# A change to a kernel

A Trainium2 kernel in raw Bass. Each change is traced through the code before it is run; then its result is given, and at the end why.

## The inputs

The reference program's inputs, by name, type and shape:

~~~text
L0_attn_hidden_states: float32 [1, 1024, 256]
L0_attn_ln1_w: float32 [256]
L0_attn_W_in: float32 [256, 770]
L0_attn_conv_w: float32 [4, 512]
L0_attn_conv_b: float32 [512]
L0_attn_dt_bias: float32 [2]
L0_attn_A_log: float32 [2]
L0_attn_D: float32 [2]
L0_attn_norm_w: float32 [256]
L0_attn_W_out: float32 [256, 256]
L0_attn_ln2_w: float32 [256]
L0_attn_w1: float32 [256, 1024]
L0_attn_w3: float32 [256, 1024]
L0_attn_w2: float32 [1024, 256]
L0_ffn_factors: float32 [8, 256, 256]
L0_ffn_bias: float32 [256]
L1_attn_W_Q: float32 [32, 256, 64]
L1_attn_W_K: float32 [8, 256, 64]
L1_attn_W_V: float32 [8, 256, 64]
L1_attn_W_O: float32 [8, 64, 256]
L1_ffn_gate_w: float32 [8, 256]
L1_ffn_w1: float32 [8, 704, 256]
L1_ffn_w3: float32 [8, 704, 256]
L1_ffn_w2: float32 [8, 256, 704]
~~~

## The kernel

This version passes the check below. Parts that the changes do not touch are left out, as marked.

~~~python
from contextlib import ExitStack
import numpy as np
import concourse.bass as bass
from concourse import mybir
F32 = mybir.dt.float32
F32R = mybir.dt.float32r
BF16 = mybir.dt.bfloat16
I32 = mybir.dt.int32
U32 = mybir.dt.uint32
ALU = mybir.AluOpType
ACT = mybir.ActivationFunctionType
AX_X = mybir.AxisListType.X
P = 128
T = 1024
TT = T // P
D = 256
KD = D // P
GT = 4
GROUPS = TT // GT
GW = GT * P
EPS = 1e-5
H_SSD = 2
N_IN = 770
CONV_BLOCKS = 4
TAPS = 4
FF = 1024
FB = FF // P
RANK = 8
HEADS = 8
DH = 64
QH = 32 // HEADS
QKV = HEADS * DH
QB = QKV // P
E = 8
I = 704
IH = I // 2
IB = (I + P - 1) // P
ILAST = I - (IB - 1) * P
TOP = 2
TILES_MAX = TOP * T // P + E - 1
SLOT_TILES = E * TT + 1
SLOT_W = D + 4
MASK = -1.0e30
C_LN1, C_NORM, C_LN2, C_CONVW, C_CONVB, C_DTB, C_ALOG, C_D = 0, 2, 4, 6, 22, 26, 28, 30
N_SMALL = 32
C_IDENT, C_LE, C_GT, C_LT, C_ONES, C_NEGS, C_NEGA, C_IOTA = 0, 128, 256, 384, 512, 640, 768, 896
C_TOKEN = C_IOTA + 24
N_CONST = C_TOKEN + TT + 1
def build(nc, x_in, small_in, const_in, w_in, w_out, f_w13, f_w2, factors, ffn_bias, wq, wk, wv, wo,
          gate, m_w1, m_w3, m_w2, m_w2t, out):
    slots_in = nc.dram_tensor("expert_in", [SLOT_TILES * P, SLOT_W], F32, kind="Internal").ap()
    with ExitStack() as ctx:
        def sb(name, cols, dt=F32):
            return ctx.enter_context(nc.sbuf_tensor(name, [P, cols], dt))
        def sem(name):
            return ctx.enter_context(nc.semaphore(name))
        def view(tensor, start, *dims):
            n = int(np.prod(dims))
            a = tensor[:, start:start + n]
            if len(dims) == 2:
                return a.rearrange("p (a b) -> p a b", a=dims[0])
            if len(dims) == 3:
                return a.rearrange("p (a b c) -> p a b c", a=dims[0], b=dims[1])
            return a
        def overlay(name, below, cols):
            with ExitStack() as scope:
                if below:
                    scope.enter_context(nc.sbuf_tensor(name + "_below", [P, below], F32))
                return scope.enter_context(nc.sbuf_tensor(name, [P, cols], F32R))
        K_AT = 2 * E * KD * I - HEADS * T
        k_hi = view(overlay("k_hi", K_AT, HEADS * T), 0, HEADS, T)
        FAC_AT = -(-KD * N_IN // 8) * 8
        WQ_AT = FAC_AT + RANK * KD * D
        qkv_w = [view(overlay(name, below, 3 * KD * QKV), 0, 3, KD * QKV)
                 for name, below in (("qkv_w_hi", WQ_AT + KD * QKV), ("qkv_w_lo", FAC_AT + KD * D))]
        hT_lo = view(overlay("hT_lo", WQ_AT + QH * KD * QKV + KD * T, KD * T), 0, KD, T)
        A_AT = WQ_AT + QH * KD * QKV + 2 * KD * T
        ffn_a = [view(overlay(name, A_AT + i * FB * GW, FB * GW), 0, FB, GW) for i, name in enumerate(("ffn_a_hi", "ffn_a_lo"))]
        early = sb("early", 2 * E * KD * I)
        k_lo = view(overlay("k_lo", QB * T, QB * T), 0, QB, T)
        fw13_split = [view(overlay(name, below, 2 * KD * FF), 0, 2 * KD, FF)
                      for name, below in (("ffn_w_hi", E * IB * D - 2 * KD * FF), ("ffn_w_lo", 0))]
        fw2_split = [view(overlay(name, below, FB * D), 0, FB, D)
                     for name, below in (("ffn_w2_hi", 2 * KD * FF + FB * D), ("ffn_w2_lo", 2 * KD * FF))]
        mid = sb("mid", E * IB * D)
        at = 0
        win_sb = view(early, at, KD, N_IN); at += FAC_AT
        fac_sb = view(early, at, RANK, KD * D); at += RANK * KD * D
        wq_sb = view(early, at, QH, KD * QKV); at += QH * KD * QKV
        zs = view(early, at, KD, T); kv_at = at; at += KD * T
        yg = view(early, at, KD, T); at += KD * T
        xpad = view(early, at, CONV_BLOCKS, T + TAPS - 1)
        at += CONV_BLOCKS * (T + TAPS - 1)
        cv = view(early, at, CONV_BLOCKS, T)
        at += CONV_BLOCKS * T
        assert at <= 2 * E * KD * I
# ... lines 97 to 99 left out
        ew1 = view(early, 0, E, KD * I)
        ew3 = view(early, E * KD * I, E, KD * I)
        at = 0
        fw13 = mid[:, at:at + 2 * KD * FF].rearrange("p (w k n) -> p w k n", w=2, k=KD); at += 2 * KD * FF
# ... lines 104 to 113 left out
        assert at <= E * IB * D
        qT = view(mid, 0, QB, T)
        v_sb = view(mid, 2 * QB * T, TT, QKV)
        ew2 = view(mid, 0, E, IB * D)
        q_split = view(overlay("q_split", 5120, HEADS * P), 0, HEADS, P)
        work = sb("work", 7 * 1024)
        wo_sb = view(work, 6144, QB, D)
        sgate = [view(work, 0, GW), view(work, GW, GW)]
        at = 0
# ... lines 123 to 128 left out
        cst = sb("cst", N_CONST)
        ident, le_m, gt_m, lt_m, ones = (cst[:, c:c + P] for c in (C_IDENT, C_LE, C_GT, C_LT, C_ONES))
        iota = cst[:, C_IOTA:C_IOTA + 24]
        small = sb("small", N_SMALL)
# ... lines 133 to 174 left out
        with nc.sbuf_tensor("rows", [P, 2 * TT * D + KD * T + TT * SLOT_W], F32) as rows_t:
# ... lines 176 to 189 left out
        ps = ctx.enter_context(nc.psum_tensor("ps", [P, 8, 512], F32))
# ... lines 191 to 196 left out
        s_e13, s_e2 = sem("expert_w13_loaded"), sem("expert_w2_loaded")
# ... lines 198 to 218 left out
        s_xb, s_mx, s_x2 = sem("x_plus_bias"), sem("mixing"), sem("x2")
        s_qkv, s_qa, s_qd = sem("qkv"), sem("qkv_scalar"), sem("qkv_vector")
        s_qhi, s_qs = sem("q_hi"), sem("q_split")
        s_sc, s_max, s_pr, s_pt, s_pT, s_pv = (sem(n) for n in (
            "scores", "row_max", "exponentials", "probs_transposed", "pT", "attended"))
# ... lines 224 to 243 left out
        FILLS = GROUPS * 12
        W_PARTS = ((0, 0), (1, 0), (0, 1))
        PARTS = ((0, 0), (0, 1), (1, 0))
        def is_k(q):
            return 4 <= q % 12 < 8
        def scalar_fills(q):
            return sum(is_k(i) or i % 2 == 0 for i in range(q + 1))
        def vector_fills(q):
            return sum(is_k(i) or i % 2 == 1 for i in range(q + 1))
        def qv_dst(q):
            g, j = divmod(q, 12)
            if j < 4:
                return qT[:, j, g * GW:(g + 1) * GW], float(DH) ** -0.5
            return v_sb[:, g * GT + j - 8, :], 1.0
        def k_parts(q):
            g, j = divmod(q, 12)
            c = slice(g * GW, (g + 1) * GW)
            for h in range(2):
                half, other = slice(h * DH, (h + 1) * DH), slice((1 - h) * DH, (2 - h) * DH)
                n = 2 * (j - 4) + h
                yield half, k_hi[half, n, c], k_hi[other, n, c], k_lo[half, j - 4, c]
        block = ctx.enter_context(nc.Block())
        PH_MIX, PH_FFN, PH_FAC, PH_ATT, PH_MOE = range(5)
        NORMS = [(PH_MIX, 0), (PH_MIX, 1), (PH_FFN, 0), (PH_FFN, 1), (PH_FAC, 0), (PH_ATT, 0), (PH_FAC, 1), (PH_ATT, 1)]
        def norms_to(ph, g):
            return NORMS.index((ph, g)) + 1
        def mixer_bank(t):
            return ps[:, 3 + t // 2, (t % 2) * D:(t % 2 + 1) * D]
        def mixing_bank(t):
            at = (t % 2) * D
            return ps[:, 2 + t // 2 if t < GT else (t - GT) // 2, at:at + D]
        IN_FILLS = [(g, fb) for g in range(GROUPS) for fb in range(2, 6)] + [(g, fb) for g in range(GROUPS)
                                                                            for fb in range(2)]
        LAST = TILES_MAX - 1
        @block.sync
        def _(sp):
            xv = x_in.rearrange("(t p) d -> p t d", p=P)
            for g in range(GROUPS):
                sp.dma_start(x[:, g * GT:(g + 1) * GT, :], xv[:, g * GT:(g + 1) * GT, :]).then_inc(s_x[g], 16)
            sp.dma_start(win_sb, w_in.rearrange("(k p) n -> p k n", p=P)).then_inc(s_win, 16)
            sp.dma_start(wout_sb, w_out.rearrange("(k p) n -> p k n", p=P)).then_inc(s_mixw, 16)
            sp.dma_start(fac_sb, factors).then_inc(s_fac, 16)
            sp.dma_start(wq_sb, wq).then_inc(s_wq, 16)
            sp.dma_start(fw13, f_w13).then_inc(s_ffnw, 16)
            sp.dma_start(fw2, f_w2.rearrange("(f p) n -> p f n", p=P)).then_inc(s_ffnw, 16)
            sp.dma_start(bias_sb[:, :], ffn_bias).then_inc(s_gate, 16)
            sp.dma_start(gate_sb, gate).then_inc(s_gate, 16)
            sp.wait_ge(s_pad, 1)
            for e in range(E):
                sp.dma_start(slots_in[e * T:(e + 1) * T, :].rearrange("(t p) w -> p t w", p=P),
                             pad[:, :].unsqueeze(1).broadcast_to([P, TT, SLOT_W])).then_inc(s_padded, 16)
            sp.dma_start(slots_in[E * T:, :], pad[:, :]).then_inc(s_padded, 16)
            sp.wait_ge(s_r2, TT)
            for dst, w in zip(qkv_src[1:], (wk, wv)):
                sp.dma_start(dst, w.rearrange("p k n -> p (k n)")).then_inc(s_kv, 16)
            sp.wait_ge(s_x1, TT)
            sp.dma_start(wo_sb, wo.rearrange("(c p) n -> p c n", p=P)).then_inc(s_wo, 16)
            sp.wait_ge(s_qa, scalar_fills(FILLS - 1))
            sp.wait_ge(s_qd, vector_fills(FILLS - 1))
            early_w3 = (K_AT - E * KD * I) // (KD * I)
            for e in range(E):
                sp.dma_start(ew1[:, e], m_w1[:, e]).then_inc(s_e13, 16)
            for e in range(early_w3):
                sp.dma_start(ew3[:, e], m_w3[:, e]).then_inc(s_e13, 16)
            sp.dma_start(out[T:, :], pad[:, 0:D]).then_inc(s_out, 16)
            for t in range(TT - 1):
                sp.wait_ge(s_x3, t + 1)
                sp.dma_start(out[t * P:(t + 1) * P, :], x[:, t, :]).then_inc(s_out, 16)
            for e in range(early_w3, E):
                heads_over = -(-(E * KD * I + (e + 1) * KD * I - K_AT) // T)
                sp.wait_ge(s_sc, (TT - 1) * HEADS + min(heads_over, HEADS))
                sp.dma_start(ew3[:, e], m_w3[:, e]).then_inc(s_e13, 16)
            sp.wait_ge(s_sc, TT * HEADS)
            below_v = 2 * QB * T // (IB * D)
            for e in range(below_v):
                sp.dma_start(ew2[:, e, 0:(IB - 1) * D], m_w2[:, e]).then_inc(s_e2, 16)
            sp.wait_ge(s_pv, TT * HEADS // 2)
            for e in range(below_v, E):
                sp.dma_start(ew2[:, e, 0:(IB - 1) * D], m_w2[:, e]).then_inc(s_e2, 16)
            sp.dma_start(mid[0:ILAST, :].rearrange("p (e r) -> p e r", e=E)[:, :, (IB - 1) * D:],
                         m_w2t).then_inc(s_e2, 16)
            sp.wait_ge(s_x3, TT)
            sp.dma_start(out[(TT - 1) * P:T, :], x[:, TT - 1, :]).then_inc(s_out, 16)
            def load_slots(i, b):
                tile = nc.sync.value_load(region[0:1, bass.ds(i, 1)], min_val=0, max_val=SLOT_TILES - 1)
                sp.dma_start(xs[:, b], slots_in[bass.ts(tile, P), :]).then_inc(s_xs[b], 16)
            sp.wait_ge(s_table, 1)
            sp.wait_ge(s_scat, TOP * TT * 16)
            for b in range(2):
                load_slots(b, b)
            with sp.Fori(0, LAST // 2 - 1) as j:
                for b in range(2):
                    sp.wait_ge(s_ext, 2 * j + b + 1)
                    sp.wait_ge(s_dest, 2 * j + b + 1)
                    load_slots(2 * j + b + 2, b)
            sp.wait_ge(s_ext, LAST - 1)
            sp.wait_ge(s_dest, LAST - 1)
            load_slots(LAST, 0)
            sp.wait_ge(s_eys, 16 * TILES_MAX)
        @block.gpsimd
        def _(pool):
            n_pool = [0]
            def link(ins):
                n_pool[0] += 1
                ins.then_inc(s_pool, 1)
                pool.wait_ge(s_pool, n_pool[0])
            nc.gpsimd.memset(mhalf[:, :], -0.5).then_inc(s_pool0, 1)
            nc.gpsimd.memset(xpad[:, :, 0:TAPS - 1], 0.0).then_inc(s_pool0, 1)
            pool.wait_ge(s_pool0, 2)
            nc.gpsimd.memset(pad[:, 0:D], 0.0)
            nc.gpsimd.memset(pad[:, D + 1:D + 2], -1.0)
            nc.gpsimd.memset(pad[:, D + 2:], 0.0)
            def by_head(a):
                return a.rearrange("p (h l) -> p h l", h=H_SSD)
            def along(a):
                return a.unsqueeze(2).broadcast_to([P, H_SSD, P])
            def rstds(ph, g):
                pool.wait_ge(s_var, norms_to(ph, g))
                c = slice(g * GT, (g + 1) * GT)
                nc.gpsimd.tensor_tensor(rstd[:, c], veps[:, c], mhalf[:, c], ALU.pow).then_inc(s_rstd, 1)
                if ph == PH_MIX:
                    pool.wait_ge(s_var2, g + 1)
                    nc.gpsimd.tensor_tensor(rstd2[:, c], veps2[:, c], mhalf[:, c],
                                            ALU.pow).then_inc(s_rstd2, 1)
            for g in range(GROUPS):
                rstds(PH_MIX, g)
            pool.wait_ge(s_const, 16)
            nc.gpsimd.tensor_copy(pad[:, D:D + 1], cst[:, C_TOKEN + TT:C_TOKEN + TT + 1]).then_inc(s_pad, 1)
            pool.wait_ge(s_fac, 16)
            for r in range(1, RANK):
                link(nc.gpsimd.tensor_tensor(fac_sb[:, 0], fac_sb[:, 0], fac_sb[:, r], ALU.add))
            nc.gpsimd.tensor_scalar(fac_sb[:, 0], fac_sb[:, 0], float(1.0 / np.sqrt(RANK)), None,
                                    ALU.mult).then_inc(s_fsum, 1)
            for c in range(TT):
# ... lines 378 to 380 left out
                if c >= 2:
                    pool.wait_ge(s_front_seg, c - 1)
                nc.gpsimd.tensor_tensor(by_head(ramp[:, b]), le_m.unsqueeze(1).broadcast_to([P, H_SSD, P]),
                                        along(dts[1][:, c, :]), ALU.mult).then_inc(s_ramp, 1)
                if c == 0:
# ... lines 386 to 390 left out
                if c < TT - 1:
                    nc.gpsimd.tensor_tensor(by_head(ddx[:, b]), tok[:, b, 0:P].unsqueeze(1).broadcast_to([P, H_SSD, P]),
                                            along(dts[2][:, c, :]), ALU.mult).then_inc(s_ddx, 1)
                if c > 0:
                    pool.wait_ge(s_exp, c + 1)
                    nc.gpsimd.tensor_tensor(by_head(ce[:, b]), cv[:, 2:4, c * P:(c + 1) * P],
                                            by_head(decays[:, b, 2 * P:]), ALU.mult).then_inc(s_ce, 1)
            pool.wait_ge(s_yv, 1)
            nc.gpsimd.tensor_tensor(rstd2[:, :], veps2[:, :], mhalf[:, :], ALU.pow).then_inc(s_yr, 1)
            rstds(PH_FFN, 0)
            pool.wait_ge(s_f2hi, 1)
            nc.gpsimd.tensor_tensor(fw2_split[1], fw2, fw2_split[0].bitcast(F32), ALU.subtract).then_inc(s_f2lo, 1)
            rstds(PH_FFN, 1)
            for t in range(TT):
                pool.wait_ge(s_r2, t + 1)
                nc.gpsimd.tensor_tensor(x[:, t, :], x[:, t, :], xn[:, t, :], ALU.add).then_inc(s_xr, 1)
            pool.wait_ge(s_wq, 16)
            for r in range(1, QH):
                ins = nc.gpsimd.tensor_tensor(wq_sb[:, 0], wq_sb[:, 0], wq_sb[:, r], ALU.add)
                if r < QH - 1:
                    link(ins)
            ins.then_inc(s_wqsum, 1)
            pool.wait_ge(s_gate, 32)
            for g in range(GROUPS):
                rstds(PH_FAC, g)
                for t in range(g * GT, (g + 1) * GT):
                    pool.wait_ge(s_hh, GT * (norms_to(PH_FAC, g) - 1) + t % GT + 1)
                    nc.gpsimd.tensor_tensor(x[:, t, :], x[:, t, :], bias_sb[:, :], ALU.add).then_inc(s_xb, 1)
                rstds(PH_ATT, g)
            def split_queries(m):
                i, pair = divmod(m, HEADS // 2)
                if m >= HEADS // 2:
                    pool.wait_ge(s_sc, 2 * (m - HEADS // 2) + 2)
                for h in range(2):
                    half, other = slice(h * DH, (h + 1) * DH), slice((1 - h) * DH, (2 - h) * DH)
                    nc.gpsimd.tensor_copy(q_split[half, 2 * pair + h, :],
                                          qT[half, pair, i * P:(i + 1) * P]).then_inc(s_qhi, 1)
                pool.wait_ge(s_qhi, 2 * m + 2)
                for h in range(2):
                    half, other = slice(h * DH, (h + 1) * DH), slice((1 - h) * DH, (2 - h) * DH)
                    nc.gpsimd.tensor_tensor(q_split[other, 2 * pair + h, :], qT[half, pair, i * P:(i + 1) * P],
                                            q_split[half, 2 * pair + h, :].bitcast(F32), ALU.subtract).then_inc(s_qs, 1)
                    pool.wait_ge(s_qs, 2 * m + h + 1)
            pool.wait_ge(s_padded, (E + 1) * 16)
            pool.wait_ge(s_rstd, GROUPS * PH_MOE)
            pool.wait_ge(s_qa, scalar_fills(QB - 1))
            pool.wait_ge(s_qd, vector_fills(QB - 1))
            for m in range(HEADS // 2):
                split_queries(m)
            for i in range(TT + 2):
                if i + 1 < TT:
                    for pair in range(2):
                        split_queries((i + 1) * HEADS // 2 + pair)
                if i >= 2:
                    t = i - 2
                    pool.wait_ge(s_slots, t + 1)
                    for k in range(TOP):
                        nc.gpsimd.indirect_dma_start(
                            out=slots_in, out_offset=bass.IndirectOffsetOnAxis(ap=slot_i[:, t, k:k + 1], axis=0),
                            in_=slot_rows[:, t, :], in_offset=None).then_inc(s_scat, 16)
                if 1 <= i <= TT:
                    t = i - 1
                    pool.wait_ge(s_var, GROUPS * PH_MOE + t + 1)
                    nc.gpsimd.tensor_tensor(rstd[:, t:t + 1], veps[:, t:t + 1], mhalf[:, t:t + 1],
                                            ALU.pow).then_inc(s_rstd, 1)
                    pool.wait_ge(s_rstd, GROUPS * PH_MOE + t + 1)
                if i + 1 < TT:
                    if i >= 2:
                        pool.wait_ge(s_scat, (i - 1) * TOP * 16)
                    for pair in range(2, 4):
                        split_queries((i + 1) * HEADS // 2 + pair)
            def return_rows(i, b, first=False):
                pool.wait_ge(s_eyc, i + 1)
                if not first:
                    pool.wait_ge(s_eys, 16 * i)
                    pool.wait_ge(s_idle, i)
                nc.gpsimd.tensor_tensor(rstd2[:, 0:1], mhalf[:, 0:1], mhalf[:, 0:1], ALU.mult).then_inc(s_idle, 1)
                nc.gpsimd.indirect_dma_start(
                    out=out, out_offset=bass.IndirectOffsetOnAxis(ap=dest_now[:, b:b + 1], axis=0),
                    in_=ey[:, b], in_offset=None, compute_op=ALU.add).then_inc(s_eys, 16)
# ... lines 471 to 478 left out
        def _(act):
            n_act = [0]
            def link(ins):
                n_act[0] += 1
                ins.then_inc(s_act, 1)
                act.wait_ge(s_act, n_act[0])
            def feature_major(ph, g, scale_col=None):
                act.wait_ge(s_tr, norms_to(ph, g))
                for k in range(KD):
                    dst = (hT_hi if ph in (PH_FFN, PH_ATT) else hT)[:, k, g * GW:(g + 1) * GW]
                    if scale_col is None:
                        last = nc.scalar.copy(dst, ps[:, k, :])
                    else:
                        last = nc.scalar.activation(dst, ps[:, k, :], ACT.Copy,
                                                    scale=small[:, scale_col + k:scale_col + k + 1])
                last.then_inc(s_hT, 1)
# ... lines 495 to 516 left out
            def convolved(g):
                for c in range(CONV_BLOCKS):
                    act.wait_ge(s_conv, g * 12 + 8 + c + 1)
                    a = cv[:, c, g * GW:(g + 1) * GW]
                    nc.scalar.activation(a, a, ACT.Silu).then_inc(s_xbc, 1)
# ... lines 522 to 535 left out
            def squares(c):
                act.wait_ge(s_yg, c + 1)
                if c >= 2:
                    act.wait_ge(s_ss, c - 1)
                nc.scalar.activation(sq[:, c % 2].rearrange("p (h l) -> p h l", h=H_SSD),
                                     yg[:, :, c * P:(c + 1) * P], ACT.Square).then_inc(s_sq, 1)
            def chunk(c):
                b = c % 2
                act.wait_ge(s_front_tr, c + 1)
                if c >= 2:
                    act.wait_ge(s_st, c - 1)
                nc.scalar.copy(tok[:, b], ps[:, 0, 0:2 * P]).then_inc(s_tok, 1)
                act.wait_ge(s_front_seg, c + 1)
                nc.scalar.activation(decays[:, b], ps[:, 2, :], ACT.Exp).then_inc(s_exp, 1)
# ... lines 550 to 564 left out
            def act_hi(q):
                act.wait_ge(s_fa, q + 1)
                nc.scalar.copy(ffn_a[0][:, q % FB, :], ffn_act[q % 2]).then_inc(s_ahi, 1)
# ... lines 568 to 586 left out
            for q in range(FILLS):
# ... lines 588 to 591 left out
                if is_k(q):
                    act.wait_ge(s_qkv, q + 1)
                    for half, hi, hi_other, lo in k_parts(q):
                        nc.scalar.copy(hi, ps[half, 2 + q % 6, :])
                        last = nc.scalar.copy(hi_other, ps[half, 2 + q % 6, :])
                    last.then_inc(s_qa, 1)
                elif q % 2 == 0:
                    act.wait_ge(s_qkv, q + 1)
                    dst, scale = qv_dst(q)
                    nc.scalar.activation(dst, ps[:, 2 + q % 6, :], ACT.Copy, scale=scale).then_inc(s_qa, 1)
            def attend(u):
                i, n = divmod(u, HEADS)
                w = (i + 1) * P
                act.wait_ge(s_max, u + 1)
                if u >= 4:
                    act.wait_ge(s_pt, u - 3)
                src = ps[:, 2 * (u % 2):2 * (u % 2) + 2, :].rearrange("p a b -> p (a b)")[:, 0:w]
                nc.scalar.activation(probs[u % 4][:, 0:w], src, ACT.Exp, bias=nmax[:, u:u + 1],
                                     accum_out=psums[:, u:u + 1]).then_inc(s_pr, 1)
            def probs_feature_major(u):
                w = (u // HEADS + 1) * P
                act.wait_ge(s_pt, u + 1)
                if u >= 4:
                    act.wait_ge(s_pv, u // 2 - 1)
                nc.scalar.copy(pT[u % 4][:, 0:w],
                               ps[:, 4:6, :].rearrange("p a b -> p (a b)")[:, 0:w]).then_inc(s_pT, 1)
            def z_feature_major(i):
                act.wait_ge(s_pv, (i + 1) * HEADS // 2)
                if i >= 1:
                    act.wait_ge(s_ao, i)
                nc.scalar.copy(zT.rearrange("p a b -> p (a b)"), ps[:, 6 + i % 2, :]).then_inc(s_zT, 1)
            def routed_feature_major(i):
                act.wait_ge(s_rT, i + 1)
                if i >= 2:
                    act.wait_ge(s_lg, i - 1)
                nc.scalar.copy(routed_T[:, i % 2], ps[:, 6 + i % 2, 0:D]).then_inc(s_rTc, 1)
            def logits_exp(i):
                act.wait_ge(s_lmax, i + 1)
                nc.scalar.activation(prob_e[:, i, :], ps[:, 6 + i % 2, D:D + E], ACT.Exp, bias=rs[0][:, i:i + 1],
                                     accum_out=rs[1][:, i:i + 1]).then_inc(s_lexp, 1)
# ... lines 632 to 642 left out
            def expert_silu(i):
                act.wait_ge(s_eg, i + 1)
                act.wait_ge(s_ea, i)
                nc.scalar.activation(eg, ps[:, 0:2, 0:IH], ACT.Silu).then_inc(s_esg, 1)
            def expert_aT(i, b):
                act.wait_ge(s_eat, i + 1)
                nc.scalar.copy(eaT[:, b, 0:4, :].rearrange("p a b -> p (a b)"), ps[:, 4, :]).then_inc(s_eaa, 1)
            def expert_y(i, b, first=False):
                act.wait_ge(s_ey, i + 1)
                act.wait_ge(s_now, i + 1)
                if not first:
                    act.wait_ge(s_eys, 16 * (i - 1))
                nc.scalar.activation(ey[:, b], ps[:, 6, 0:D], ACT.Copy, scale=w_now[:, b:b + 1]).then_inc(s_eyc, 1)
            def weights_hi(e, w):
                nc.scalar.copy(split_w[w][0].rearrange("p k n -> p (k n)").unsqueeze(1),
                               (ew1, ew3)[w][:, bass.ds(e, 1), :]).then_inc(s_whi[w], 1)
            def expert_of(i):
                return nc.scalar.value_load(eid[0:1, bass.ds(i, 1)], min_val=0, max_val=E - 1)
            def slot_tile_hi(i, b):
                act.wait_ge(s_ext, i + 1)
                nc.scalar.copy(xsT[0][b], ps[:, 7, 0:D].rearrange("p (k t) -> p k t", k=KD)).then_inc(s_xhi, 1)
            def next_weights(i, first=False):
                if first:
                    act.wait_ge(s_eg, 1)
                    nc.scalar.activation(eg, ps[:, 0:2, 0:IH], ACT.Silu).then_inc(s_esg, 1)
                else:
                    expert_silu(i)
                e = expert_of(i + 1)
                weights_hi(e, 0)
                act.wait_ge(s_eu, i + 1)
                nc.scalar.copy(idle_act[:, 0:1], mhalf[:, 0:1])
                weights_hi(e, 1)
            act.wait_ge(s_eid, 1)
            act.wait_ge(s_e13, 2 * E * 16)
            act.wait_ge(s_out, (TT + 1) * 16)
            act.wait_ge(s_lg, TT)
# ... lines 679 to 685 left out
            def body(i, b, first=False):
                slot_tile_hi(i + 2, b)
                expert_aT(i, b)
                next_weights(i + 1)
                expert_y(i, b, first)
# ... lines 691 to 702 left out
        def _(dve):
            n_dve = [0]
            def link(ins):
                n_dve[0] += 1
                ins.then_inc(s_dve, 1)
                dve.wait_ge(s_dve, n_dve[0])
            V = nc.vector
# ... lines 710 to 729 left out
            def normalise(ph, src, g):
                dve.wait_ge(s_rstd, norms_to(ph, g))
                for t in range(g * GT, (g + 1) * GT):
                    if ph > 0:
                        dve.wait_ge(s_tr, norms_to(ph - 1, g))
                    if ph == PH_FFN:
                        V.tensor_scalar(hh[:, t, :], src[:, t, :], rstd[:, t:t + 1], None,
                                        ALU.mult).then_inc(s_hh, 1)
                    else:
                        V.tensor_scalar(hh[:, t, :], src[:, t, :], mv[:, t, 0:1], rstd[:, t:t + 1],
                                        ALU.subtract, ALU.mult).then_inc(s_hh, 1)
# ... lines 741 to 767 left out
            def row(c):
                return small[:, c:c + H_SSD].unsqueeze(1).broadcast_to([P, TT, H_SSD])
# ... lines 770 to 774 left out
            def convolve(g):
                dve.wait_ge(s_evac, (g + 1) * CONV_BLOCKS)
                for k in range(TAPS - 1):
                    for c in range(CONV_BLOCKS):
                        if k:
                            dve.wait_ge(s_conv, (g * (TAPS - 1) + k - 1) * CONV_BLOCKS + c + 1)
                        a = cv[:, c, g * GW:(g + 1) * GW]
                        V.scalar_tensor_tensor(a, xpad[:, c, k + g * GW:k + (g + 1) * GW],
                                               small[:, C_CONVW + 4 * c + k:C_CONVW + 4 * c + k + 1], a,
                                               ALU.mult, ALU.add).then_inc(s_conv, 1)
# ... lines 785 to 805 left out
            def masked(c):
                b = c % 2
                dve.wait_ge(s_front_g, c + 1)
                dve.wait_ge(s_exp, c + 1)
                if c >= 2:
                    dve.wait_ge(s_y, c - 1)
                for h in range(H_SSD):
                    last = V.scalar_tensor_tensor(
                        mt[:, b, h * P:(h + 1) * P], ps[:, 1, h * P:(h + 1) * P], dts[0][:, c, h:h + 1],
                        decays[:, b, h * P:(h + 1) * P], ALU.mult, ALU.mult)
                last.then_inc(s_mt, 1)
# ... lines 817 to 841 left out
            def mixer_residual(t):
                dve.wait_ge(s_mo, t - t % 2 + 2)
                V.scalar_tensor_tensor(xn[:, t, :], mixer_bank(t), rstd2[:, t:t + 1], xn[:, t, :],
                                       ALU.mult, ALU.add).then_inc(s_r2, 1)
            def feature_major_lo(ph, g):
                dve.wait_ge(s_hT, norms_to(ph, g))
                c = slice(g * GW, (g + 1) * GW)
                for k in range(KD):
                    hi = hT_hi[:, k, c].bitcast(F32)
                    if ph == PH_FFN:
                        last = V.scalar_tensor_tensor(hT_lo[:, k, c], ps[:, k, :], small[:, C_LN2 + k:C_LN2 + k + 1],
                                                      hi, ALU.mult, ALU.subtract)
                    else:
                        last = V.tensor_tensor(hT_lo[:, k, c], ps[:, k, :], hi, ALU.subtract)
                last.then_inc(s_hTlo, 1)
            def ffn_w_lo(f):
                dve.wait_ge(s_fwhi, f + 1)
                c = slice(f * P, (f + 1) * P)
                V.tensor_tensor(fw13_split[1][:, :, c], fw13.rearrange("p w k n -> p (w k) n")[:, :, c],
                                fw13_split[0][:, :, c].bitcast(F32), ALU.subtract).then_inc(s_fwlo, 1)
            def qkv_w_lo(j):
                dve.wait_ge(s_pwhi, j + 1)
                V.tensor_tensor(qkv_w[1][:, j, :], qkv_src[j], qkv_w[0][:, j, :].bitcast(F32),
                                ALU.subtract).then_inc(s_pwlo, 1)
            def act_lo(q):
                dve.wait_ge(s_ahi, q + 1)
                V.tensor_tensor(ffn_a[1][:, q % FB, :], ffn_act[q % 2], ffn_a[0][:, q % FB, :].bitcast(F32),
                                ALU.subtract).then_inc(s_alo, 1)
# ... lines 870 to 885 left out
            def ffn_residual(tiles):
                for t in tiles:
                    dve.wait_ge(s_fo, t + 1)
                    dve.wait_ge(s_xr, t + 1)
                    V.tensor_tensor(x[:, t, :], x[:, t, :], ps[:, 6 + t % 2, 0:D], ALU.add).then_inc(s_x1, 1)
            def mixing_residual(tiles):
                for t in tiles:
                    dve.wait_ge(s_mx, t - t % 2 + 2)
                    dve.wait_ge(s_xb, t + 1)
                    V.tensor_tensor(x[:, t, :], x[:, t, :], mixing_bank(t), ALU.add).then_inc(s_x2, 1)
# ... lines 896 to 924 left out
            for q in range(FILLS):
# ... lines 926 to 932 left out
                if is_k(q):
                    dve.wait_ge(s_qa, scalar_fills(q))
                    for half, hi, hi_other, lo in k_parts(q):
                        last = V.tensor_tensor(lo, ps[half, 2 + q % 6, :], hi.bitcast(F32), ALU.subtract)
                    last.then_inc(s_qd, 1)
                elif q % 2:
                    dve.wait_ge(s_qkv, q + 1)
                    dst, scale = qv_dst(q)
                    V.tensor_scalar(dst, ps[:, 2 + q % 6, :], scale, None, ALU.mult).then_inc(s_qd, 1)
            def row_max(u):
                w = (u // HEADS + 1) * P
                dve.wait_ge(s_sc, u + 1)
                src = ps[:, 2 * (u % 2):2 * (u % 2) + 2, :].rearrange("p a b -> p (a b)")[:, 0:w]
                V.tensor_reduce(nmax[:, u:u + 1], src, AX_X, ALU.max, negate=True).then_inc(s_max, 1)
            def normalised(u):
                w = (u // HEADS + 1) * P
                dve.wait_ge(s_pr, u + 1)
                V.reciprocal(pinv[:, u:u + 1], psums[:, u:u + 1]).then_inc(s_pinv, 1)
                dve.wait_ge(s_pinv, u + 1)
                V.tensor_scalar(probs[u % 4][:, 0:w], probs[u % 4][:, 0:w], pinv[:, u:u + 1], None,
                                ALU.mult).then_inc(s_pn, 1)
            def add_attention(i):
                dve.wait_ge(s_ao, i + 1)
                V.tensor_tensor(x[:, i, :], x[:, i, :], ps[:, 6 + i % 2, 0:D], ALU.add).then_inc(s_x3, 1)
            iota_e = iota[:, 0:E].unsqueeze(1).broadcast_to([P, TOP, E])
            def route_variance(t):
                dve.wait_ge(s_x3, t + 1)
                link(V.bn_stats(stats[:, t, :], x[:, t, :]))
                link(V.bn_aggr(mv[:, t, :], stats[:, t, :]))
                V.tensor_scalar(veps[:, t:t + 1], mv[:, t, 1:2], EPS, None, ALU.add).then_inc(s_var, 1)
            def route_normalise(t):
                dve.wait_ge(s_rstd, GROUPS * PH_MOE + t + 1)
                V.tensor_scalar(hh[:, t, :], x[:, t, :], mv[:, t, 0:1], rstd[:, t:t + 1],
                                ALU.subtract, ALU.mult).then_inc(s_hh, 1)
            def route_max(t):
                dve.wait_ge(s_lg, t + 1)
                V.tensor_reduce(rs[0][:, t:t + 1], ps[:, 6 + t % 2, D:D + E], AX_X, ALU.max,
                                negate=True).then_inc(s_lmax, 1)
            def route_choice(t):
                dve.wait_ge(s_lexp, t + 1)
                link(V.reciprocal(rs[2][:, t:t + 1], rs[1][:, t:t + 1]))
                link(V.tensor_scalar(prob_e[:, t, :], prob_e[:, t, :], rs[2][:, t:t + 1], None, ALU.mult))
                link(V.max(top_v[:, t, :], prob_e[:, t, :]))
                link(V.max_index(top_i[:, t, :], top_v[:, t, :], prob_e[:, t, :]))
                link(V.tensor_copy(top_f[:, t, :], top_i[:, t, 0:TOP]))
                link(V.tensor_tensor(onehot[:, t], iota_e, top_f[:, t, :].unsqueeze(2).broadcast_to([P, TOP, E]),
                                     ALU.is_equal))
                V.tensor_tensor(chosen[:, t, :], onehot[:, t, 0, :], onehot[:, t, 1, :],
                                ALU.add).then_inc(s_chosen, 1)
            def route_tail(t):
                V.tensor_copy(slot_rows[:, t, D:D + 1], cst[:, C_TOKEN + t:C_TOKEN + t + 1])
                V.tensor_copy(slot_rows[:, t, D + 1:D + 2], top_f[:, t, 0:1])
                link(V.tensor_tensor(rs[3][:, t:t + 1], top_v[:, t, 0:1], top_v[:, t, 1:2], ALU.add))
                link(V.reciprocal(rs[4][:, t:t + 1], rs[3][:, t:t + 1]))
                V.tensor_scalar(slot_rows[:, t, D + 2:], top_v[:, t, 0:TOP], rs[4][:, t:t + 1], None, ALU.mult)
            def route_slots(t):
                dve.wait_ge(s_cnt, t + 1)
                before = ps[:, 6 + t % 2, D + E:D + 2 * E]
                totals = ps[:, 6 + t % 2, D + 2 * E:D + 3 * E]
                V.tensor_tensor(rank_e[:, t, :], base_e[:, t, :], before, ALU.add)
                link(V.tensor_tensor(base_e[:, t + 1, :], base_e[:, t, :], totals, ALU.add))
                link(V.tensor_tensor(slot_e[:, t], onehot[:, t],
                                     rank_e[:, t, :].unsqueeze(1).broadcast_to([P, TOP, E]), ALU.mult))
                link(V.tensor_reduce(slot_f[:, t, :], slot_e[:, t], AX_X, ALU.add))
                V.tensor_copy(slot_i[:, t, :], slot_f[:, t, :]).then_inc(s_slots, 1)
# ... lines 998 to 1032 left out
            def expert_act(i, b):
                dve.wait_ge(s_esg, i + 1)
                dve.wait_ge(s_eu, i + 1)
                V.tensor_tensor(ea[:, b].rearrange("p (a c) -> p a c", a=2), eg, ps[:, 2:4, 0:IH],
                                ALU.mult).then_inc(s_ea, 1)
            def expert_xT(i, b):
                dve.wait_ge(s_xhi, i + 1)
                V.tensor_tensor(xsT[1][b], ps[:, 7, 0:D].rearrange("p (k t) -> p k t", k=KD), xsT[0][b].bitcast(F32),
                                ALU.subtract).then_inc(s_exT, 1)
                now = bass.ds(i, 1)
                V.tensor_copy(dest[:, now], xs[:, b, D:D + 1])
                V.tensor_scalar(w_first[:, now], xs[:, b, D + 1:D + 2], eid_f[:, now], xs[:, b, D + 2:D + 3],
                                ALU.is_equal, ALU.mult)
                V.tensor_scalar(w_second[:, now], xs[:, b, D + 1:D + 2], eid_f[:, now], xs[:, b, D + 3:D + 4],
                                ALU.not_equal, ALU.mult).then_inc(s_dest, 1)
            def weights_lo(i, w, e):
                dve.wait_ge(s_whi[w], i + 1)
                hi, lo = (a.rearrange("p k n -> p (k n)").unsqueeze(1) for a in split_w[w])
                V.tensor_tensor(lo, (ew1, ew3)[w][:, bass.ds(e, 1), :], hi.bitcast(F32),
                                ALU.subtract).then_inc(s_wlo[w], 1)
            def expert_of(i):
                return nc.vector.value_load(eid[0:1, bass.ds(i, 1)], min_val=0, max_val=E - 1)
            def slot_tails(i, b, first=False):
                dve.wait_ge(s_dest, i + 1)
                if not first:
                    dve.wait_ge(s_eys, 16 * (i - 1))
                now = bass.ds(i, 1)
                V.tensor_copy(dest_now[:, b:b + 1], dest[:, now])
                V.tensor_tensor(w_now[:, b:b + 1], w_first[:, now], w_second[:, now], ALU.add).then_inc(s_now, 1)
            def expert_aT(i, b):
                dve.wait_ge(s_eat, i + 1)
                V.tensor_copy(eaT[:, b, 4, :], ps[:, 5, 0:P])
                V.tensor_copy(eaT[0:ILAST, b, 5, :], ps[0:ILAST, 5, P:2 * P]).then_inc(s_ead, 1)
# ... lines 1066 to 1075 left out
            def body(i, b, first=False):
                e = expert_of(i + 2)
                expert_xT(i + 2, b)
                expert_aT(i, b)
                slot_tails(i, b, first)
                expert_act(i + 1, 1 - b)
                for w in range(2):
                    weights_lo(i + 2, w, e)
# ... lines 1084 to 1095 left out
        def _(pe):
# ... lines 1097 to 1132 left out
            mm(ps[:, 6, 0:16], gt_m, da, start=True, stop=True)
            mm(ps[:, 6, 16:32], ones, da, start=True, stop=True).then_inc(s_decp, 1)
            def front(c):
                cols = slice(c * P, (c + 1) * P)
# ... lines 1137 to 1151 left out
                mm(ps[:, 2, 0:2 * P], ident_b[:, :], neg_s[:, :], start=False, stop=True)
                mm(ps[:, 2, 2 * P:4 * P], ones, rmp, start=True, stop=True).then_inc(s_front_seg, 1)
                if c >= 1:
                    pe.wait_ge(s_mt, c)
                mm(ps[:, 1, 0:2 * P], cv[:, 1, cols], cv[:, 2:4, cols], start=True, stop=True).then_inc(s_front_g, 1)
            def back(c):
                b = c % 2
                if c >= 1:
                    pe.wait_ge(s_state, c)
                if c < TT - 1:
                    pe.wait_ge(s_ddx, c + 1)
                    mm(ps[:, 5, 0:2 * P], tok[:, b, P:2 * P], ddx[:, b], start=True, stop=True).then_inc(s_st, 1)
                pe.wait_ge(s_mt, c + 1)
                if c >= 2:
# ... lines 1166 to 1173 left out
            def square_sum(c):
                pe.wait_ge(s_sq, c + 1)
                for h in range(H_SSD):
                    last = mm(ps[:, 7, c:c + 1], sq[:, c % 2, h * P:(h + 1) * P], ones[:, 0:1],
                              start=(h == 0), stop=(h == 1))
                last.then_inc(s_ss, 1)
# ... lines 1180 to 1188 left out
            for t in range(TT):
                for k in range(KD):
                    last = mm(mixer_bank(t), yg[:, k, t * P:(t + 1) * P], wout_sb[:, k, :],
                              start=(k == 0), stop=(k == KD - 1))
                last.then_inc(s_mo, 1)
            transposes(PH_FFN, 0)
            def mixing(g):
                pe.wait_ge(s_fsum, 1)
                pe.wait_ge(s_hT, norms_to(PH_FAC, g))
                for t in range(g * GT, (g + 1) * GT):
                    for k in range(KD):
                        last = mm(mixing_bank(t), hT[:, k, t * P:(t + 1) * P], mixed_w[:, k, :],
                                  start=(k == 0), stop=(k == KD - 1))
                    last.then_inc(s_mx, 1)
            pe.wait_ge(s_ffnw, 32)
            pe.wait_ge(s_r2, TT)
            for g in range(GROUPS):
                pe.wait_ge(s_hT, norms_to(PH_FFN, g))
                for f in range(FB):
# ... lines 1208 to 1211 left out
                    for w in range(2):
                        for part, (pw, ph) in enumerate(W_PARTS):
                            if f == 0 and ph:
                                pe.wait_ge(s_hTlo, g + 1)
                            for k in range(KD):
                                last = mm(ps[:, 2 + 2 * w + q % 2, :],
                                          fw13_split[pw][:, w * KD + k, f * P:(f + 1) * P],
                                          hT_split[ph][:, k, g * GW:(g + 1) * GW],
# ... lines 1220 to 1222 left out
                for t in range(g * GT, (g + 1) * GT):
# ... lines 1224 to 1230 left out
                    for part, (pw, pa) in enumerate(W_PARTS):
                        if t % GT == 0 and pa:
                            pe.wait_ge(s_alo, (g + 1) * FB)
                        for f in range(FB):
                            last = mm(ps[:, 6 + t % 2, 0:D], ffn_a[pa][:, f, (t % GT) * P:(t % GT + 1) * P],
                                      fw2_split[pw][:, f, :], start=(part == 0 and f == 0),
                                      stop=(part == 2 and f == FB - 1))
# ... lines 1238 to 1240 left out
            for q in range(GROUPS * 12):
# ... lines 1242 to 1254 left out
                if q >= 6:
                    if is_k(q - 6) or q % 2:
                        pe.wait_ge(s_qd, vector_fills(q - 6))
                    else:
                        pe.wait_ge(s_qa, scalar_fills(q - 6))
                bank = ps[:, 2 + q % 6, :]
                for part, (pw, ph) in enumerate(W_PARTS):
                    if j == 0 and ph:
                        pe.wait_ge(s_hTlo, GROUPS + g + 1)
                    for k in range(KD):
                        ends = dict(start=(part == 0 and k == 0), stop=(part == 2 and k == KD - 1))
                        if j < 8:
                            at = k * QKV + (j % 4) * P
                            last = mm(bank, qkv_w[pw][:, j // 4, at:at + P], hT_split[ph][:, k, g * GW:(g + 1) * GW],
                                      **ends)
                        else:
                            t = g * GT + j - 8
                            last = mm(bank, hT_split[ph][:, k, t * P:(t + 1) * P],
                                      qkv_w[pw][:, 2, k * QKV:(k + 1) * QKV], **ends)
                last.then_inc(s_qkv, 1)
            pe.wait_ge(s_qa, scalar_fills(FILLS - GT - 1))
            pe.wait_ge(s_qd, vector_fills(FILLS - GT - 1))
            def scores(u):
                i, n = divmod(u, HEADS)
                half = slice(64 * (n % 2), 64 * (n % 2) + 64)
                if u >= 2:
                    pe.wait_ge(s_pr, u - 1)
                pe.wait_ge(s_qs, 2 * (u // 2) + 2)
                for a in range(i // 4 + 1):
                    w = min((i + 1) * P - a * 512, 512)
                    mm(ps[:, 2 * (u % 2) + a, 0:w], q_split[:, n, :], k_hi[:, n, a * 512:a * 512 + w],
                       start=True, stop=False)
                    mm(ps[:, 2 * (u % 2) + a, 0:w], q_split[half, n, :], k_lo[half, n // 2, a * 512:a * 512 + w],
                       start=False, stop=(a < i // 4))
                c = (i % 4) * P
                mm(ps[:, 2 * (u % 2) + i // 4, c:c + P], ident_b[:, :], neg_a[:, :],
                   start=False, stop=True).then_inc(s_sc, 1)
            def probs_transposed(u):
                i, n = divmod(u, HEADS)
                pe.wait_ge(s_pn, u + 1)
                if u >= 1:
                    pe.wait_ge(s_pT, u)
                for j in range(i + 1):
                    last = nc.tensor.transpose(ps[:, 4 + j // 4, (j % 4) * P:(j % 4 + 1) * P],
                                               probs[u % 4][:, j * P:(j + 1) * P], ident)
                last.then_inc(s_pt, 1)
            def attended(m):
                i, pair = divmod(m, HEADS // 2)
                pe.wait_ge(s_pT, 2 * m + 2)
                if pair == 0 and i >= 2:
                    pe.wait_ge(s_slots, i - 1)
                for j in range(i + 1):
                    for h in range(2):
                        n = 2 * pair + h
                        last = mm(ps[h * DH:(h + 1) * DH, 6 + i % 2, pair * P:(pair + 1) * P],
                                  v_sb[:, j, n * DH:(n + 1) * DH], pT[(2 * m + h) % 4][:, j * P:(j + 1) * P],
                                  start=(j == 0), stop=(j == i))
                last.then_inc(s_pv, 1)
            def attention_out(i):
                pe.wait_ge(s_zT, i + 1)
                for c in range(QB):
                    last = mm(ps[:, 6 + i % 2, 0:D], zT[:, c, :], wo_sb[:, c, :], start=(c == 0), stop=(c == QB - 1))
                last.then_inc(s_ao, 1)
            pe.wait_ge(s_wo, 16)
            def route_transposed(i):
                pe.wait_ge(s_hh, TT * PH_MOE + i + 1)
                for k in range(KD):
                    last = nc.tensor.transpose(ps[:, 6 + i % 2, k * P:(k + 1) * P], hh[:, i, k * P:(k + 1) * P], ident)
                last.then_inc(s_rT, 1)
            def route_logits(i):
                pe.wait_ge(s_rTc, i + 1)
                for k in range(KD):
                    last = mm(ps[:, 6 + i % 2, D:D + E], routed_T[:, i % 2, k * P:(k + 1) * P], gate_sb[:, k, :],
                              start=(k == 0), stop=(k == KD - 1))
                last.then_inc(s_lg, 1)
            def route_counts(i):
                pe.wait_ge(s_chosen, i + 1)
                mm(ps[:, 6 + i % 2, D + E:D + 2 * E], lt_m, chosen[:, i, :], start=True, stop=True)
                mm(ps[:, 6 + i % 2, D + 2 * E:D + 3 * E], ones, chosen[:, i, :], start=True, stop=True).then_inc(s_cnt, 1)
            pe.wait_ge(s_gate, 32)
            for u in range((TT + 1) * HEADS + 5):
                if u < TT * HEADS:
                    scores(u)
                if u == 3:
                    pe.wait_ge(s_qa, scalar_fills(FILLS - 1))
                    pe.wait_ge(s_qd, vector_fills(FILLS - 1))
                if 3 <= u < TT * HEADS + 3:
                    probs_transposed(u - 3)
# ... lines 1343 to 1352 left out
            def expert_x(i, b):
                pe.wait_ge(s_xs[b], 8 * (i - b) + 16)
                for k in range(KD):
                    last = nc.tensor.transpose(ps[:, 7, k * P:(k + 1) * P], xs[:, b, k * P:(k + 1) * P], ident)
                last.then_inc(s_ext, 1)
            def expert_up(i, b):
                pe.wait_ge(s_exT, i + 1)
                for w, done in enumerate((s_eg, s_eu)):
                    pe.wait_ge(s_wlo[w], i + 1)
                    for a in range(2):
                        for k in range(KD):
                            for px, pw in PARTS:
                                last = mm(ps[:, 2 * w + a, 0:IH], xsT[px][b][:, k, :],
                                          split_w[w][pw][:, k, a * IH:(a + 1) * IH],
                                          start=(k == 0 and px == pw), stop=(k == KD - 1 and px == 1))
                    last.then_inc(done, 1)
            def expert_aT(i, b):
                pe.wait_ge(s_ea, i + 1)
                for c in range(IB):
                    w = min(P, I - c * P)
                    last = nc.tensor.transpose(ps[0:w, 4 + c // 4, (c % 4) * P:(c % 4 + 1) * P],
                                               ea[:, b, c * P:c * P + w], ident)
                last.then_inc(s_eat, 1)
            def expert_down(i, b, first=False):
                e = nc.tensor.value_load(eid[0:1, bass.ds(i, 1)], min_val=0, max_val=E - 1)
                pe.wait_ge(s_eaa, i + 1)
                pe.wait_ge(s_ead, i + 1)
                if not first:
                    pe.wait_ge(s_eyc, i)
                we = ew2[:, bass.ds(e, 1), :].rearrange("p e (c n) -> p (e c) n", c=IB)
                for c in range(IB):
                    w = min(P, I - c * P)
                    last = mm(ps[:, 6, 0:D], eaT[0:w, b, c, :], we[0:w, c, :], start=(c == 0), stop=(c == IB - 1))
                last.then_inc(s_ey, 1)
            pe.wait_ge(s_e13, 2 * E * 16)
            pe.wait_ge(s_table, 1)
            expert_x(0, 0)
# ... lines 1390 to 1393 left out
            def body(i, b, first=False):
                pe.wait_ge(s_exT, i + 2)
                expert_x(i + 2, b)
                expert_aT(i, b)
                expert_up(i + 1, 1 - b)
                expert_down(i, b, first)
# ... lines 1400 to 1423 left out
def kernel(**inputs):
# ... lines 1425 to 1427 left out
    def cols(v, n):
        return v.reshape(n, P).T
    def chunks(w):
        return w.reshape(w.shape[0] // P, P, w.shape[1]).transpose(1, 0, 2)
# ... lines 1432 to 1438 left out
    def heads(w):
        return w.reshape(HEADS, KD, P, DH).transpose(2, 1, 0, 3).reshape(P, KD, QKV)
    def expert_up(w):
        return w.transpose(2, 0, 1).reshape(KD, P, E, I).transpose(1, 2, 0, 3).reshape(P, E, KD * I)
# ... lines 1443 to 1466 left out
    for name, v in data.items():
        v = np.ascontiguousarray(v)
        arrays[name] = v
        args.append(nc.dram_tensor(name, v.shape, mybir.dt.from_np(v.dtype), kind="ExternalInput").ap())
    out = nc.dram_tensor("out", (T + P, D), F32, kind="ExternalOutput").ap()
# ... lines 1472 to 1475 left out
~~~

## The check

Each version is built for the chip and then run in the instruction-level simulator with its race detector on. The run must end, and the outputs must be finite and agree with the reference within bounds. A version can fail by a data race, a semaphore race, a deadlock, NaN or inf, wrong values, a read of memory that it has not written, or a refusal by the build. The simulator fills memory that was never written with NaN and refuses most reads of bytes that still belong to an earlier tile.

## Change 1, to the kernel above

~~~diff
--- before.py
+++ after.py
@@ -69,6 +69,8 @@
                 return scope.enter_context(nc.sbuf_tensor(name, [P, cols], F32R))
         K_AT = 2 * E * KD * I - HEADS * T
         k_hi = view(overlay("k_hi", K_AT, HEADS * T), 0, HEADS, T)
+        QA_AT = K_AT - HEADS * P
+        q_hi_alone = view(overlay("q_hi_alone", QA_AT, HEADS * P), 0, HEADS, P)
         FAC_AT = -(-KD * N_IN // 8) * 8
         WQ_AT = FAC_AT + RANK * KD * D
         qkv_w = [view(overlay(name, below, 3 * KD * QKV), 0, 3, KD * QKV)
@@ -300,7 +302,8 @@
             sp.dma_start(wo_sb, wo.rearrange("(c p) n -> p c n", p=P)).then_inc(s_wo, 16)
             sp.wait_ge(s_qa, scalar_fills(FILLS - 1))
             sp.wait_ge(s_qd, vector_fills(FILLS - 1))
-            early_w3 = (K_AT - E * KD * I) // (KD * I)
+            early_w3 = (QA_AT - E * KD * I) // (KD * I)
+            below_k = (K_AT - E * KD * I) // (KD * I)
             for e in range(E):
                 sp.dma_start(ew1[:, e], m_w1[:, e]).then_inc(s_e13, 16)
             for e in range(early_w3):
@@ -309,11 +312,13 @@
             for t in range(TT - 1):
                 sp.wait_ge(s_x3, t + 1)
                 sp.dma_start(out[t * P:(t + 1) * P, :], x[:, t, :]).then_inc(s_out, 16)
-            for e in range(early_w3, E):
+            for e in range(below_k, E):
                 heads_over = -(-(E * KD * I + (e + 1) * KD * I - K_AT) // T)
                 sp.wait_ge(s_sc, (TT - 1) * HEADS + min(heads_over, HEADS))
                 sp.dma_start(ew3[:, e], m_w3[:, e]).then_inc(s_e13, 16)
             sp.wait_ge(s_sc, TT * HEADS)
+            for e in range(early_w3, below_k):
+                sp.dma_start(ew3[:, e], m_w3[:, e]).then_inc(s_e13, 16)
             below_v = 2 * QB * T // (IB * D)
             for e in range(below_v):
                 sp.dma_start(ew2[:, e, 0:(IB - 1) * D], m_w2[:, e]).then_inc(s_e2, 16)
@@ -422,10 +427,14 @@
                 if m >= HEADS // 2:
                     pool.wait_ge(s_sc, 2 * (m - HEADS // 2) + 2)
                 for h in range(2):
+                    nc.gpsimd.tensor_scalar(q_hi_alone[:, 2 * pair + h, :], qT[:, pair, i * P:(i + 1) * P],
+                                            (le_m, gt_m)[h][:, DH - 1:DH], None, ALU.mult).then_inc(s_qhi, 1)
+                pool.wait_ge(s_qhi, 4 * m + 2)
+                for h in range(2):
                     half, other = slice(h * DH, (h + 1) * DH), slice((1 - h) * DH, (2 - h) * DH)
                     nc.gpsimd.tensor_copy(q_split[half, 2 * pair + h, :],
                                           qT[half, pair, i * P:(i + 1) * P]).then_inc(s_qhi, 1)
-                pool.wait_ge(s_qhi, 2 * m + 2)
+                pool.wait_ge(s_qhi, 4 * m + 4)
                 for h in range(2):
                     half, other = slice(h * DH, (h + 1) * DH), slice((1 - h) * DH, (2 - h) * DH)
                     nc.gpsimd.tensor_tensor(q_split[other, 2 * pair + h, :], qT[half, pair, i * P:(i + 1) * P],
@@ -433,8 +442,8 @@
                     pool.wait_ge(s_qs, 2 * m + h + 1)
             pool.wait_ge(s_padded, (E + 1) * 16)
             pool.wait_ge(s_rstd, GROUPS * PH_MOE)
-            pool.wait_ge(s_qa, scalar_fills(QB - 1))
-            pool.wait_ge(s_qd, vector_fills(QB - 1))
+            pool.wait_ge(s_qa, scalar_fills(FILLS - 1))
+            pool.wait_ge(s_qd, vector_fills(FILLS - 1))
             for m in range(HEADS // 2):
                 split_queries(m)
             for i in range(TT + 2):
@@ -1276,7 +1285,6 @@
             pe.wait_ge(s_qd, vector_fills(FILLS - GT - 1))
             def scores(u):
                 i, n = divmod(u, HEADS)
-                half = slice(64 * (n % 2), 64 * (n % 2) + 64)
                 if u >= 2:
                     pe.wait_ge(s_pr, u - 1)
                 pe.wait_ge(s_qs, 2 * (u // 2) + 2)
@@ -1284,7 +1292,7 @@
                     w = min((i + 1) * P - a * 512, 512)
                     mm(ps[:, 2 * (u % 2) + a, 0:w], q_split[:, n, :], k_hi[:, n, a * 512:a * 512 + w],
                        start=True, stop=False)
-                    mm(ps[:, 2 * (u % 2) + a, 0:w], q_split[half, n, :], k_lo[half, n // 2, a * 512:a * 512 + w],
+                    mm(ps[:, 2 * (u % 2) + a, 0:w], q_hi_alone[:, n, :], k_lo[:, n // 2, a * 512:a * 512 + w],
                        start=False, stop=(a < i // 4))
                 c = (i % 4) * P
                 mm(ps[:, 2 * (u % 2) + i // 4, c:c + P], ident_b[:, :], neg_a[:, :],
~~~

### Trace

1. The hunks, in order.
 - (a) A new overlay `q_hi_alone`, [128, 8, 128] F32R, at `QA_AT = K_AT - HEADS * P`, inside the bytes of `early`.
 - (b) sync: `early_w3` is now derived from `QA_AT`, and `below_k` from `K_AT`.
 - (c) sync: the s_sc-paced loop runs `range(below_k, E)`; `range(early_w3, below_k)` loads after `sp.wait_ge(s_sc, TT * HEADS)`.
 - (d) gpsimd `split_queries`: two `tensor_scalar` writes of `q_hi_alone`, with s_qhi waits at 4m+2 and 4m+4.
 - (e) gpsimd: the s_qa and s_qd waits before the first split move from QB-1 to FILLS-1.
 - (f) PE `scores`: the low matmul takes `q_hi_alone[:, n, :]` and the whole `k_lo[:, n // 2]` instead of a half.

2. Numbers for (a), in fp32 columns of `early`.
 - 2*E*KD*I = 22528 and HEADS*T = 8192, so K_AT = 14336 and QA_AT = 13312.
 - `q_hi_alone` covers 13312..14336. Head n starts at 13312 + 128n, so heads 6 and 7 cover 14080..14336.
 - `k_hi` starts at 14336, so these two do not overlap.
 - Earlier tenants: FAC_AT = 1544, WQ_AT = 5640, and `wq_sb` ends at 9736. `hT_lo` starts at 5640+4096+2048 = 11784 and ends at 13832. `yg` has those same columns, and `xpad` starts at 13832. `ffn_a` starts at A_AT = 13832.

3. Can the first write of `q_hi_alone` hit a live `hT_lo` (13312..13832)?
 - The QKV matmuls read `hT_split[ph]` up to the last fill. Gpsimd now waits `s_qa, scalar_fills(FILLS - 1)` and `s_qd, vector_fills(FILLS - 1)`.
 - Each evacuation waits s_qkv, directly or through s_qa for K, so every QKV matmul has completed. The mixer and FFN tenants are older still.
 - Hunk (e) closes this overlap.

4. Does (e) make a cycle?
 - PE issues all 48 fills before `scores(0)`, which waits `s_qs >= 2`. The scalar and vector engines finish their fills without needing s_qs. PE's own FILLS-1 wait at u == 3 depends on the same evacuations.
 - No cycle arises in these lines.

5. Semaphore counts in (d).
 - Each m adds four to s_qhi: two `tensor_scalar`, then two `tensor_copy`. For m = 0 the waits are 2 and 4; for m = 16, 66 and 68; for m = 31, 126 and 128.
 - All increments come from gpsimd in sequence, each wait is at the exact total issued so far, and nothing later is in flight. No foreign increment can meet a wait.
 - s_qs remains 2 per m. It is incremented after the s_qhi waits, so `scores(u)` waiting `2 * (u // 2) + 2` covers `q_hi_alone` too.

6. Legality and values of (d) and (f).
 - The operands are SBUF only, with a [128, 1] fp32 scalar from `cst`; gpsimd waited `s_const` earlier.
 - Column 63 of `le_m` and of `gt_m` should select partitions 0..63 and 64..127. The constants are left out, so the names carry that.
 - With those masks, head 2*pair keeps the lower half of q and zeroes the upper, so the full `k_lo` contraction gives the old half product. `k_lo` is written on both halves by `k_parts`, and `PE` waits for all K fills, FILLS-GT-1, before scores.
 - The operand values look right.

7. Reuse of `q_hi_alone` across tiles: `split_queries(m)` for m >= 4 waits `s_sc >= 2*(m-4)+2`. For m = 31 that is 56, so scores 54 and 55, the last readers of heads 6 and 7 of tile 6, are complete. The write is ordered after them.

8. Loads of `ew3`. Expert e covers 11264 + 1408e .. 11264 + 1408(e+1).
 - `early_w3` = (13312-11264)//1408 = 2048//1408 = 1. Expert 0 covers 11264..12672, below `q_hi_alone`. It loads after the fills, so it is clear of `hT_lo`.
 - `below_k` = 3072//1408 = 2. Expert 1 covers 12672..14080, over heads 0 to 5 of `q_hi_alone`. It loads after s_sc >= 64, when all scores are done, so this closes.
 - The total on s_e13 is 8 + 1 + 6 + 1 = 16 loads, which matches `2 * E * 16`.

9. Expert 2 covers 14080..15488. Is its head part, 14080..14336, free when it loads?
 - Those are exactly heads 6 and 7 of `q_hi_alone`, 256 columns. Expert 2 is in `range(below_k, E)`.
 - `heads_over` = ceil((11264 + 4224 - 14336)/1024) = ceil(1152/1024) = 2, so the wait is `s_sc >= 56 + 2 = 58`. That proves scores 0..57 complete, which releases heads 0 and 1 of `k_hi` only.
 - `scores(62)` and `scores(63)` read `q_hi_alone[:, 6]` and `[:, 7]` for tile 7, and raise s_sc to 63 and 64. The wait at 58 does not cover them.

10. Does the writer side add another conflict?
 - `split_queries(31)` writes heads 6 and 7 of tile 7 after s_sc >= 56. s_sc reaching 58 needs `scores(57)`, which needs s_qs >= 58, so m = 28 is done. Nothing there requires m = 31.
 - The DMA of expert 2 is therefore unordered with this gpsimd write as well as with the two PE reads.

11. Can the earlier sync waits supply the missing order?
 - The strongest is `sp.wait_ge(s_x3, 7)`, from `add_attention(6)` after `attention_out(6)`. That needs `attended(27)`, hence probabilities 54 and 55, transposed at u = 57 and 58.
 - Where `attention_out(6)` sits among the PE steps is in lines left out (1343 to 1352). By its data needs it can come at about u = 60, before scores(62). Only a place after scores(63), or a vector-queue place after `row_max(63)`, would order the DMA.
 - The old code paces expert 2 by s_sc at 58 and expert 7 at 64. Those waits would be idle if s_x3 already implied 64, which points to the earlier place but does not prove it.

12. The remaining loads: expert 3 starts at 15488, above `q_hi_alone`, and its `k_hi` waits are unchanged. `ew2` lies in `mid`; its first loads now follow only one more DMA. No further fault appears.

13. Forecast. The new buffer's top 256 columns are overwritten by the load of `ew3[:, 2]`, released at s_sc 58, while gpsimd's m = 31 write and scores 62 and 63 still need them. No printed wait orders them. The race detector should report SBUF accesses with no order between them, before any wrong result is compared. The remaining doubt is the unprinted place of `attention_out(6)`.

Verdict before the run: it fails with a data race (chance of passing: 7 in 100).

### Result

The version failed with a data race.

~~~text
RaceCondition: Single-core race (core 0)
WRITE(early) without proper synchronization with prior op READ(q_hi_alone) which is PE instruction #1561, but this WRITE is only synchronized with PE instructions through #1541. The current op is SDMA packets on HWDGE queue of SP (qSPDynamicHW) engines 0,1,2,3,4,5,6,7,8,9,10,11,12,13,14,15 (#39 on engine 0).
Prior Instruction I-5707 :  PE Matmult out=[dt.float32@ps_set+512:[[4096, 128], [1, 512]]] in=[dt.float32r@k_lo_set+3584:[[4096, 128], [1, 512]], dt.float32r@q_hi_alone_set+768:[[1024, 128], [1, 128]]] start_tensor_calc=False stop_tensor_calc=False tile_size=(128, 128) tile_position=(0, 0) 
Current Instruction I-104 :  SP DMACopy wait:S[scores]>=58 out=[dt.float32@early_set+14080:[[22528, 128], [1, 1408]]] in=[dt.float32@m_w3_set+2816:[[11264, 128], [1, 1408]]] queue=qSPDynamicHW mode=Copy oob_is_err=True cce_op=AluOpType.bypass single_packet=False ant_dge_precooked=True  update:S[expert_w13_loaded]+=16
~~~

## Trying a fix

Step 9 found this. The DMA to `early` at 14080, released by `S[scores]>=58`, is `ew3[:, 2]`; the PE read at `q_hi_alone` +768 is head 6, at `k_lo` +3584, hence `scores(62)`. Rounding `below_k` up defers that load until s_sc reaches 64.

~~~diff
--- before.py
+++ after.py
@@ -304,5 +304,5 @@
             sp.wait_ge(s_qd, vector_fills(FILLS - 1))
             early_w3 = (QA_AT - E * KD * I) // (KD * I)
-            below_k = (K_AT - E * KD * I) // (KD * I)
+            below_k = -(-(K_AT - E * KD * I) // (KD * I))
             for e in range(E):
                 sp.dma_start(ew1[:, e], m_w1[:, e]).then_inc(s_e13, 16)
~~~

`below_k` becomes 3, so experts 1 and 2 load after s_sc 64, which follows every score matmul and, through s_qs, the last split. Expert 3 starts at 15488, above `q_hi_alone`, and its wait at 59 frees heads 0 to 2 of `k_hi`. The loads on s_e13 stay 8 + 1 + 5 + 2 = 16, and no score waits for them. The left-out mask constants and any later fault hidden by this stop are the remaining risk. Chance of passing: 91 in 100.

The patched version passed the check.

The run confirms that moving the load of `ew3[:, 2]` behind s_sc 64 is enough for the check; the patched version was not run on a chip. This cures the fault: `scores(63)` reads head 7, so 64 is the lowest sufficient count on s_sc. It gives up the release of expert 2 at 58. Raising that wait inside the paced loop would also order it, but would hold experts 3 to 6 back too; expert 7 already waits for 64.

## Why change 1 failed

A write to overlaid bytes must be ordered after the last use of every earlier tenant of them, and that rule comes from the code's layout and the message. Before the change, the part of expert 2 below `K_AT` had no live tenant at that point, so a count derived from `k_hi` alone protected the load.

The Trainium skill's architecture overview calls unsynchronised concurrent access to the same memory a real hazard. On a chip, weights could replace the queries before those matmuls read them; timing there was not run.

The trace in hindsight. Steps 9 and 10 decided it, and both hold. Step 11 left open where `attention_out(6)` sits, as its call is left out; the message settles that doubt, since the DMA was synchronised only through PE #1541 and the read was #1561. Step 6 took the mask contents from the names `le_m` and `gt_m`, as the constants are left out; the patched version passed with them. Step 4 gives the number of fills as 48, which is false: `GROUPS` is 1024 / 128 / 4 = 2, so `FILLS` is 24. Its argument about a cycle does not use the number. Step 10's conflict with the Pool write of m = 31 was not reported by the run. The patched version does not have it: s_sc at 64 needs `scores(63)`, which needs s_qs at 64.

To carry over. When a new overlay is placed just below an existing one, recheck every paced load whose range straddles the boundary: a load that starts below it and overlaps the new buffer must be ordered after that buffer's last use, and a floor division can leave that load in the old loop.
